# A change to a kernel

A Trainium2 kernel in raw Bass. Each change is traced through the code before it is run; then its result is given, and at the end why.

## The inputs

The reference program's inputs, by name, type and shape:

~~~text
L0_attn_x: float32 [8, 512, 512]
L0_attn_W: float32 [512, 512]
L0_attn_target_W: float32 [512, 512]
L0_attn_delta_W: float32 [512, 512]
L0_ffn_W_syn: float32 [2048, 512]
L0_ffn_b_syn: float32 [2048]
L0_ffn_W_out: float32 [512, 2048]
L0_ffn_b_out: float32 [512]
L0_ffn_gamma: float32 [512]
L0_ffn_beta: float32 [512]
~~~

## The kernel

This version passes the check below.

~~~python
import concourse.bass as bass
from concourse import mybir
from contextlib import ExitStack
FP32 = mybir.dt.float32
FP16 = mybir.dt.float16
I32 = mybir.dt.int32
ALU = mybir.AluOpType
ACT = mybir.ActivationFunctionType
P = 128
TOK, D, N = 4096, 512, 2048
TILES = TOK // P
PAIRS = TILES // 2
KD = D // P
KN = N // P
QB = 4
NQ = KN // QB
BANK = 512
HALF = N // 2
TOPK = max(1, int(N * (1.0 - 0.9)))
LN_EPS = 1e-5
X_SCALE = 512.0
H_LIMIT = 16384.0
ROUNDS = 5
SPREAD = 1.27
MIDDLE = TOPK - 4.5
SIGN_MID = 2 * MIDDLE - N
SLOPE = 0.9 / (2 * N * 0.1755)
DAMP = 0.4
T_MIN = 1e-18
LOWEST = -3.0e38
def postln_kernel(nc, x, xT, wT, dwT, w_synT, b_syn, w_outT, b_out, gamma, beta, out):
    ctx = ExitStack()
    with ctx:
        def sb(name, shape, dt=FP32):
            return ctx.enter_context(nc.sbuf_tensor(name, shape, dt))
        def pb(name, shape, dt=FP32):
            return ctx.enter_context(nc.psum_tensor(name, shape, dt))
        def sem(name):
            return ctx.enter_context(nc.semaphore(name))
        def sem2(name):
            return [sem(f"{name}{j}") for j in range(2)]
        ZS, XS = 3, 4
        zring = sb("zring", [P, ZS * 2 * N])
        w_sb = sb("w_sb", [P, N])
        h_sb = sb("h_sb", [P, 2 * N])
        junk = sb("junk", [P, 2, N], FP16)
        t_syn = sb("t_syn", [P, KD, N], FP16)
        t_out = sb("t_out", [P, KN, D], FP16)
        weff = sb("weff", [P, KD, D])
        bias_z = sb("bias_z", [P, N])
        bout_bc = sb("bout_bc", [P, D])
        gamma_bc = sb("gamma_bc", [P, D])
        beta_bc = sb("beta_bc", [P, D])
        xT_sb = sb("xT_sb", [P, KD, 2 * P])
        x_sb = sb("x_sb", [P, 2, D])
        u_sb = sb("u_sb", [P, 2, D])
        x1_sb = sb("x1_sb", [P, 2, D])
        x1b = sb("x1b", [P, XS * 2 * D])
        x1g = sb("x1g", [P, XS * 2 * D])
        x1hi = sb("x1hi", [P, 2, KD, P], FP16)
        x1lo = sb("x1lo", [P, 2, KD, P], FP16)
        hhi = sb("hhi", [P, NQ, QB, P], FP16)
        hlo = sb("hlo", [P, NQ, QB, P], FP16)
        r_sb = sb("r_sb", [P, 2, D])
        y_sb = sb("y_sb", [P, 2, D])
        ident = sb("ident", [P, P])
        ones = sb("ones", [P, P])
        place = sb("place", [P, 8])
        cst = sb("cst", [P, 2])
        st1, st2, st3 = (sb(f"st{k}", [P, 2, 6]) for k in (1, 2, 3))
        mv1, mv2, mv3 = (sb(f"mv{k}", [P, 2, 2]) for k in (1, 2, 3))
        rs1, rs2, rs3 = (sb(f"rs{k}", [P, 2, 2]) for k in (1, 2, 3))
        zsum = sb("zsum", [P, 2, 2])
        zsq = sb("zsq", [P, 2])
        tq = sb("tq", [P, 2, 8])
        negt = sb("negt", [P, 2])
        ngh = sb("ngh", [P, 2])
        dev = sb("dev", [P, 2, 2])
        signs = sb("signs", [P, 2])
        signs_fin = sb("signs_fin", [P, 2])
        t_fin = sb("t_fin", [P, 2])
        m8 = sb("m8", [P, 2, 8])
        pick = sb("pick", [P, 2, 8])
        hit = sb("hit", [P, 2])
        ok = sb("ok", [P, 2])
        thr = sb("thr", [P, 2])
        flag = sb("flag", [1, 1], I32)
        psyn = sb("psyn", [P, KD])
        pout = sb("pout", [P, 4])
        part = sb("part", [P, 2])
        sc = sb("sc", [P, 12])
        z_ps = pb("z_ps", [P, 2, HALF])
        tr_ps = [pb(f"tr_ps{k}", [P, BANK]) for k in range(2)]
        u_ps = pb("u_ps", [P, BANK])
        o_ps = pb("o_ps", [P, BANK])
        neg = x1b[:, 3 * 2 * D:3 * 2 * D + N // 2].bitcast(FP16)
        syn_in = [zring[:, k * N:(k + 1) * N] for k in range(KD)]
        out_in = [zring[:, (KD + k) * N:(KD + k + 1) * N] for k in range(2)] + \
                 [h_sb[:, k * N:(k + 1) * N] for k in range(2)]
        dw_in = w_sb[:, 0:KD * D].rearrange("p (k n) -> p k n", k=KD)
        x_loaded = sem("x_loaded")
        weff_loaded = sem("weff_loaded")
        syn_loaded = [sem(f"syn_loaded{k}") for k in range(KD)]
        out_loaded = [sem(f"out_loaded{k}") for k in range(4)]
        vec_loaded = sem("vec_loaded")
        bsyn_loaded = sem("bsyn_loaded")
        stored = sem("stored")
        consts_made = sem("consts_made")
        weff_made = sem("weff_made")
        abs_summed = sem("abs_summed")
        part_summed = sem("part_summed")
        sums_ready = sem("sums_ready")
        t_syn_made = sem("t_syn_made")
        t_out_made = sem("t_out_made")
        setup_step = sem("setup_step")
        pool_setup = sem("pool_setup")
        u_ready = sem("u_ready")
        u_read = sem("u_read")
        u_done = sem("u_done")
        ln1_bn = sem("ln1_bn")
        ln1_stats = sem("ln1_stats")
        ln1_rstd = sem("ln1_rstd")
        x1_ready = sem("x1_ready")
        x1_adds = sem("x1_adds")
        x1T_ready = sem("x1T_ready")
        x_hi = sem("x_hi")
        x_lo = sem("x_lo")
        z_ready = sem("z_ready")
        z_evac = sem("z_evac")
        squared = sem("squared")
        t_ready = sem2("t_ready")
        t_step = sem2("t_step")
        counted = sem2("counted")
        masked = sem("masked")
        max8_done = sem("max8_done")
        t_final = sem("t_final")
        selected = sem("selected")
        flag_ready = sem("flag_ready")
        flag_read = sem("flag_read")
        fb_step = sem("fb_step")
        h_ready = sem("h_ready")
        hT_ready = sem("hT_ready")
        h_hi = sem("h_hi")
        h_lo = sem("h_lo")
        m3_done = sem("m3_done")
        o_read = sem("o_read")
        ln2_bn = sem("ln2_bn")
        ln2_stats = sem("ln2_stats")
        ln2_rstd = sem("ln2_rstd")
        centred = sem("centred")
        v_done = sem("v_done")
        ln3_bn = sem("ln3_bn")
        ln3_stats = sem("ln3_stats")
        ln3_rstd = sem("ln3_rstd")
        y_ready = sem("y_ready")
        apart = sem("apart")
        eps_step = [sem(f"eps_step{k}") for k in range(3)]
        def wait(eng, s, value):
            if isinstance(value, int) and value <= 0:
                return
            eng.wait_ge(s, value)
        def wait_apart(eng, s, value):
            wait(eng, s, value)
            if not isinstance(value, int):
                eng.sem_inc(apart, 1)
        def zslot(pair, j):
            return (pair % ZS) * (2 * N) + j * N
        def xslot(pair, j):
            return (pair % XS) * (2 * D) + j * D
        def back(i, j, k):
            par = (j - k) % 2
            t = 2 * i + (j - k)
            if isinstance(t, int) and not 0 <= t < TILES:
                return None
            return i + (j - k - par) // 2, par, t
        def steps(eng, body, first, last, lag, ahead=0):
            lo, hi = -(-lag // 2), TILES // 2 - ahead
            for s in range(first, 2 * lo):
                body(s // 2, s % 2)
            with eng.Fori(lo, hi) as i:
                for j in range(2):
                    body(i, j)
            for s in range(2 * hi, last + 1):
                body(s // 2, s % 2)
        SQ, SX, SY, SS, SD, SN = 1, 2, 3, 4, 6, 7
        LAST = TILES - 1 + SN
        block = ctx.enter_context(nc.Block())
        @block.sync
        def _(sp):
            xT_v = xT.rearrange("(k p) t -> p k t", p=P)
            x_v = x.rearrange("(t p) d -> p t d", p=P)
            out_v = out.rearrange("(t p) d -> p t d", p=P)
            syn_v = w_synT.rearrange("(k p) n -> p k n", p=P)
            outw_v = w_outT.rearrange("(k p) d -> p k d", p=P)
            for k in range(KD):
                sp.dma_start(syn_in[k], syn_v[:, k, :]).then_inc(syn_loaded[k], 16)
            sp.dma_start(weff[:, :, :], wT.rearrange("(k p) n -> p k n", p=P)).then_inc(weff_loaded, 16)
            sp.dma_start(dw_in, dwT.rearrange("(k p) n -> p k n", p=P)).then_inc(weff_loaded, 16)
            def load(pair):
                wait_apart(sp, x_loaded, 32 * pair)
                wait_apart(sp, u_ready, 2 * pair)
                wait_apart(sp, u_read, 2 * pair)
                sp.dma_start(xT_sb[:, :, :], xT_v[:, :, bass.ds(pair * (2 * P), 2 * P)]).then_inc(x_loaded, 16)
                sp.dma_start(x_sb[:, :, :], x_v[:, bass.ds(pair * 2, 2), :]).then_inc(x_loaded, 16)
            load(0)
            sp.dma_start(bias_z[:, :], b_syn.rearrange("(a n) -> a n", a=1).broadcast_to([P, N]))\
                .then_inc(bsyn_loaded, 16)
            for dst, src in ((bout_bc, b_out), (gamma_bc, gamma), (beta_bc, beta)):
                sp.dma_start(dst[:, :], src.rearrange("(a n) -> a n", a=1).broadcast_to([P, D])).then_inc(vec_loaded, 16)
            for k in range(4):
                dst = out_in[k].rearrange("p (c d) -> p c d", d=D)
                sp.dma_start(dst, outw_v[:, QB * k:QB * (k + 1), :]).then_inc(out_loaded[k], 16)
            def body(i, j):
                if j == 1 and (not isinstance(i, int) or i + 1 < PAIRS):
                    load(i + 1)
                tile = back(i, j, SN)
                if tile:
                    _, par, t = tile
                    wait_apart(sp, y_ready, t + 1)
                    wait_apart(sp, stored, 16 * t)
                    sp.dma_start(out_v[:, bass.ds(t, 1), :], y_sb[:, par:par + 1, :]).then_inc(stored, 16)
            steps(sp, body, 0, LAST, SN + 1, ahead=1)
            sp.wait_ge(stored, 16 * TILES)
        @block.gpsimd
        def _(pool):
            g = nc.gpsimd
            g.memset(ident[:, :], 0.0).then_inc(pool_setup, 1)
            g.memset(ones[:, :], 1.0).then_inc(pool_setup, 1)
            g.memset(cst[:, 0:1], -0.5).then_inc(pool_setup, 1)
            g.memset(cst[:, 1:2], 0.5).then_inc(pool_setup, 1)
            for k in range(8):
                g.memset(place[:, k:k + 1], float(2 * (TOPK - 1 - k) - N)).then_inc(pool_setup, 1)
            pool.wait_ge(pool_setup, 12)
            g.affine_select(out=ident[:, :], in_=ident[:, :], compare_op=ALU.not_equal, fill=1.0, base=0,
                            pattern=[[-1, P]], channel_multiplier=1).then_inc(consts_made, 1)
            pool.wait_ge(consts_made, 1)
            def rstd(k, tile, stats, mv, rs, done, shift=True):
                _, j, t = tile
                e = 2 if shift else 1
                wait_apart(pool, stats, t + 1)
                g.tensor_scalar(rs[:, j, 1:2], mv[:, j, 1:2], LN_EPS, None, ALU.add).then_inc(eps_step[k], 1)
                wait(pool, eps_step[k], e * t + 1)
                ins = g.tensor_tensor(rs[:, j, 0:1], rs[:, j, 1:2], cst[:, 0:1], ALU.pow)
                if shift:
                    ins.then_inc(eps_step[k], 1)
                    wait_apart(pool, eps_step[k], e * t + 2)
                    ins = g.tensor_scalar(rs[:, j, 1:2], rs[:, j, 0:1], mv[:, j, 0:1], -1.0, ALU.mult, ALU.mult)
                ins.then_inc(done, 1)
            SHORT, LONG = 3, 6
            FIRST = 6
            LINKS = FIRST + SHORT + LONG * (ROUNDS - 2) + 1 + 2
            at = [0]
            def link(tile, ins):
                at[0] += 1
                ins.then_inc(t_step[tile[1]], 1)
                wait_apart(pool, t_step[tile[1]], LINKS * tile[0] + at[0])
            def first(tile):
                pair, j, t = tile
                at[0] = 0
                q = lambda c: tq[:, j, c:c + 1]
                wait_apart(pool, squared, t + 1)
                link(tile, g.tensor_scalar(q(1), zsum[:, j, 0:1], zsum[:, j, 1:2], 1.0 / N, ALU.add, ALU.mult))
                link(tile, g.tensor_tensor(q(2), q(1), q(1), ALU.mult))
                link(tile, g.tensor_scalar(q(3), zsq[:, j:j + 1], 1.0 / N, q(2), ALU.mult, ALU.subtract))
                link(tile, g.tensor_scalar(q(4), q(3), 0.0, None, ALU.max))
                link(tile, g.tensor_tensor(q(5), q(4), cst[:, 1:2], ALU.pow))
                link(tile, g.tensor_scalar(ngh[:, j:j + 1], q(5), -SLOPE, None, ALU.mult))
                g.tensor_scalar(negt[:, j:j + 1], q(5), -SPREAD, q(1), ALU.mult, ALU.subtract).then_inc(t_ready[j], 1)
            def update(tile, r):
                pair, j, t = tile
                at[0] = FIRST + (0 if r == 1 else SHORT + LONG * (r - 2))
                q = lambda c: tq[:, j, c:c + 1]
                new, old = dev[:, j, r % 2:r % 2 + 1], dev[:, j, (r + 1) % 2:(r + 1) % 2 + 1]
                wait_apart(pool, counted[j], ROUNDS * pair + r)
                link(tile, g.tensor_scalar(new, signs[:, j:j + 1], -SIGN_MID, None, ALU.add))
                if r > 1:
                    link(tile, g.tensor_tensor(q(0), new, old, ALU.mult))
                    link(tile, g.tensor_scalar(q(1), q(0), 0.0, -DAMP, ALU.is_lt, ALU.mult))
                    link(tile, g.tensor_scalar(ngh[:, j:j + 1], q(1), 1.0, ngh[:, j:j + 1], ALU.add, ALU.mult))
                link(tile, g.tensor_tensor(q(2), new, new, ALU.mult))
                link(tile, g.tensor_scalar(q(3), q(2), 8.5 ** 2, ngh[:, j:j + 1], ALU.is_gt, ALU.mult))
                ins = g.tensor_scalar(negt[:, j:j + 1], new, q(3), negt[:, j:j + 1], ALU.mult, ALU.add)
                if r == ROUNDS - 1:
                    link(tile, ins)
                    ins = g.tensor_scalar(negt[:, j:j + 1], negt[:, j:j + 1], -T_MIN, None, ALU.min)
                ins.then_inc(t_ready[j], 1)
            def final(tile):
                pair, j, t = tile
                at[0] = LINKS - 2
                q = lambda c: tq[:, j, c:c + 1]
                wait_apart(pool, counted[j], ROUNDS * (pair + 1))
                wait_apart(pool, selected, t - 1)
                g.tensor_scalar(t_fin[:, j:j + 1], negt[:, j:j + 1], -1.0, None, ALU.mult)
                link(tile, g.tensor_scalar(q(6), signs_fin[:, j:j + 1], -SIGN_MID, None, ALU.add))
                link(tile, g.tensor_tensor(q(7), q(6), q(6), ALU.mult))
                g.tensor_scalar(hit[:, j:j + 1], q(7), 7.5 ** 2, None, ALU.is_lt).then_inc(t_final, 1)
            def adds(tile):
                pair, j, t = tile
                wait_apart(pool, x1_ready, t + 1)
                wait_apart(pool, v_done, t - 2 * XS + 1)
                g.tensor_tensor(x1b[:, bass.ds(xslot(pair, j), D)], x1_sb[:, j, :], bout_bc[:, :], ALU.add)
                g.tensor_tensor(x1g[:, bass.ds(xslot(pair, j), D)], x1_sb[:, j, :], beta_bc[:, :], ALU.add)\
                    .then_inc(x1_adds, 1)
            def body(i, j):
                a, sq, X, Y, n = (back(i, j, k) for k in (0, SQ, SX, SY, SN))
                if Y:
                    update(Y, 3)
                if n:
                    rstd(1, n, ln2_stats, mv2, rs2, ln2_rstd, shift=False)
                if X:
                    update(X, 1)
                if a:
                    rstd(0, a, ln1_stats, mv1, rs1, ln1_rstd)
                if Y:
                    update(Y, 4)
                if n:
                    rstd(2, n, ln3_stats, mv3, rs3, ln3_rstd)
                if a:
                    if isinstance(i, int) and a[2] == 0:
                        pool.wait_ge(vec_loaded, 48)
                    adds(a)
                if X:
                    update(X, 2)
                if Y:
                    final(Y)
                if sq:
                    first(sq)
            steps(pool, body, 0, LAST, SN + 1)
        @block.scalar
        def _(act):
            for k in range(KD):
                act.wait_ge(syn_loaded[k], 16)
                wait(act, abs_summed, k - 1)
                nc.scalar.activation(junk[:, k % 2, :], syn_in[k], ACT.Abs, accum_out=psyn[:, k:k + 1])\
                    .then_inc(abs_summed, 1)
            def sum_out(k):
                act.wait_ge(out_loaded[k], 16)
                act.wait_ge(abs_summed, KD + k - 1)
                nc.scalar.activation(junk[:, k % 2, :], out_in[k], ACT.Abs, accum_out=pout[:, k:k + 1])\
                    .then_inc(abs_summed, 1)
            def square(tile):
                pair, j, t = tile
                if isinstance(t, int) and t < 2:
                    act.wait_ge(abs_summed, KD + 4)
                wait_apart(act, z_evac, 2 * t + 2)
                wait_apart(act, counted[j], ROUNDS * pair)
                nc.scalar.activation(junk[:, j, :], zring[:, bass.ds(zslot(pair, j), N)], ACT.Square,
                                     accum_out=zsq[:, j:j + 1]).then_inc(squared, 1)
            def count(tile, r):
                pair, j, t = tile
                wait_apart(act, t_ready[j], ROUNDS * pair + r + 1)
                if r == ROUNDS - 1:
                    wait_apart(act, selected, t - 1)
                dst = signs if r < ROUNDS - 1 else signs_fin
                nc.scalar.activation(junk[:, j, :], zring[:, bass.ds(zslot(pair, j), N)], ACT.Sign,
                                     bias=negt[:, j:j + 1], accum_out=dst[:, j:j + 1]).then_inc(counted[j], 1)
            def ln1_out(tile):
                _, j, t = tile
                act.wait_ge(ln1_rstd, t + 1)
                wait(act, x1T_ready, t - 1)
                wait(act, x1_adds, t - 1)
                nc.scalar.activation(x1_sb[:, j, :], u_sb[:, j, :], ACT.Identity, bias=rs1[:, j, 1:2],
                                     scale=rs1[:, j, 0:1]).then_inc(x1_ready, 1)
            def ln3_out(tile):
                _, j, t = tile
                act.wait_ge(ln3_rstd, t + 1)
                wait(act, stored, 16 * (t - 1))
                nc.scalar.activation(y_sb[:, j, :], r_sb[:, j, :], ACT.Identity, bias=rs3[:, j, 1:2],
                                     scale=rs3[:, j, 0:1]).then_inc(y_ready, 1)
            def hi_x(tile):
                _, j, t = tile
                wait(act, x1T_ready, t + 1)
                wait(act, z_ready, 2 * t - 2)
                nc.scalar.activation(x1hi[:, j, :, :], tr_ps[0][:, :].rearrange("p (k t) -> p k t", k=KD), ACT.Copy,
                                     scale=X_SCALE).then_inc(x_hi, 1)
            def hi_h(tile, q):
                _, j, t = tile
                wait(act, hT_ready, 4 * t + q + 1)
                wait(act, m3_done, 4 * t + q - 3)
                nc.scalar.activation(hhi[:, q, :, :], tr_ps[q % 2][:, :].rearrange("p (k t) -> p k t", k=QB),
                                     ACT.Copy).then_inc(h_hi, 1)
            def body(i, j):
                a, sq, X, Y, d, n = (back(i, j, k) for k in (0, SQ, SX, SY, SD, SN))
                if d:
                    hi_h(d, 0)
                    hi_h(d, 1)
                if X:
                    count(X, 0)
                if Y:
                    count(Y, 3)
                if d:
                    hi_h(d, 2)
                if d:
                    hi_h(d, 3)
                if a:
                    ln1_out(a)
                    hi_x(a)
                if n:
                    ln3_out(n)
                if X:
                    count(X, 1)
                if Y:
                    count(Y, 4)
                if isinstance(i, int) and a and a[2] in (0, 1):
                    sum_out(2 * a[2])
                    sum_out(2 * a[2] + 1)
                if sq:
                    square(sq)
                if X:
                    count(X, 2)
            steps(act, body, 0, LAST, SN + 1)
        @block.vector
        def _(dve):
            v = nc.vector
            nstep = [0]
            def link(ins):
                nstep[0] += 1
                ins.then_inc(setup_step, 1)
                dve.wait_ge(setup_step, nstep[0])
            dve.wait_ge(weff_loaded, 32)
            v.tensor_tensor(weff[:, :, :], weff[:, :, :], dw_in, ALU.add).then_inc(weff_made, 1)
            dve.wait_ge(abs_summed, KD)
            v.tensor_reduce(part[:, 0:1], psyn[:, :], mybir.AxisListType.X, ALU.add).then_inc(part_summed, 1)
            dve.wait_ge(sums_ready, 1)
            link(v.tensor_scalar(sc[:, 0:1], u_ps[:, 0:1], 1.0 / (N * D), None, ALU.mult))
            link(v.tensor_scalar(sc[:, 1:2], sc[:, 0:1], 1e-8, 0.5, ALU.add, ALU.mult))
            link(v.tensor_scalar(sc[:, 2:3], sc[:, 1:2], -1.0, None, ALU.mult))
            def ternary(dst, src, hi, lo, done, k):
                wait(dve, done, k)
                link(v.tensor_scalar(neg[:, :], src, lo, None, ALU.is_lt))
                v.scalar_tensor_tensor(dst, src, hi, neg[:, :], ALU.is_gt, ALU.subtract).then_inc(done, 1)
            def scaling():
                dve.wait_ge(bsyn_loaded, 16)
                link(v.tensor_reduce(sc[:, 3:4], bias_z[:, :], mybir.AxisListType.X, ALU.max))
                link(v.tensor_scalar(sc[:, 3:4], sc[:, 3:4], 0.0, None, ALU.max))
                link(v.scalar_tensor_tensor(sc[:, 4:5], sc[:, 0:1], float(D), sc[:, 3:4], ALU.mult, ALU.add))
                link(v.tensor_scalar(sc[:, 4:5], sc[:, 4:5], 1e-20, None, ALU.max))
                link(v.tensor_scalar(sc[:, 5:6].bitcast(I32), sc[:, 4:5].bitcast(I32), 0x7F800000, None,
                                     ALU.bitwise_and))
                link(v.reciprocal(sc[:, 6:7], sc[:, 5:6]))
                link(v.tensor_scalar(sc[:, 6:7], sc[:, 6:7], H_LIMIT, None, ALU.mult))
                link(v.tensor_scalar(bias_z[:, :], bias_z[:, :], sc[:, 6:7], None, ALU.mult))
                link(v.tensor_scalar(sc[:, 7:8], sc[:, 0:1], sc[:, 6:7], 1.0 / X_SCALE, ALU.mult, ALU.mult))
            def out_scale():
                dve.wait_ge(abs_summed, KD + 4)
                v.tensor_reduce(part[:, 1:2], pout[:, :], mybir.AxisListType.X, ALU.add).then_inc(part_summed, 1)
                dve.wait_ge(sums_ready, 2)
                link(v.tensor_scalar(sc[:, 8:9], o_ps[:, 0:1], 1.0 / (N * D), None, ALU.mult))
                link(v.tensor_scalar(sc[:, 9:10], sc[:, 8:9], 1e-8, 0.5, ALU.add, ALU.mult))
                link(v.tensor_scalar(sc[:, 10:11], sc[:, 9:10], -1.0, None, ALU.mult))
                link(v.tensor_scalar(sc[:, 11:12], sc[:, 5:6], sc[:, 8:9], 1.0 / H_LIMIT, ALU.mult, ALU.mult))
            def out_weights(k):
                ternary(t_out[:, QB * k:QB * (k + 1), :].rearrange("p c d -> p (c d)"), out_in[k],
                        sc[:, 9:10], sc[:, 10:11], t_out_made, k)
            def stats(st, src, step, tile):
                _, j, t = tile
                v.bn_stats(st[:, j, :], src).then_inc(step, 1)
            def aggr(st, mv, step, done, tile):
                _, j, t = tile
                wait_apart(dve, step, t + 1)
                v.bn_aggr(mv[:, j, :], st[:, j, :]).then_inc(done, 1)
            def ln1_add(tile):
                pair, j, t = tile
                dve.wait_ge(x_loaded, 32 * (pair + 1))
                dve.wait_ge(u_ready, t + 1)
                wait(dve, x1_ready, t - 1)
                v.tensor_tensor(u_sb[:, j, :], u_ps[:, :], x_sb[:, j, :], ALU.add).then_inc(u_read, 1)
            def lo_x(tile):
                _, j, t = tile
                dve.wait_ge(x_hi, t + 1)
                wait(dve, z_ready, 2 * t - 2)
                v.scalar_tensor_tensor(x1lo[:, j, :, :].rearrange("p k t -> p (k t)"), tr_ps[0][:, :], X_SCALE,
                                       x1hi[:, j, :, :].rearrange("p k t -> p (k t)"),
                                       ALU.mult, ALU.subtract).then_inc(x_lo, 1)
            def evac(tile, c):
                pair, j, t = tile
                dve.wait_ge(z_ready, 2 * t + c + 1)
                if c == 0:
                    wait(dve, t_ready[j], ROUNDS * (pair - 1) + 1)
                    wait(dve, h_ready, t - 2 * ZS + 1)
                v.scalar_tensor_tensor(zring[:, bass.ds(zslot(pair, j) + c * HALF, HALF)], z_ps[:, c, :],
                                       sc[:, 7:8], bias_z[:, c * HALF:(c + 1) * HALF], ALU.mult, ALU.add,
                                       accum_out=zsum[:, j, c:c + 1]).then_inc(z_evac, 1)
            def below(tile):
                pair, j, t = tile
                dve.wait_ge(t_final, t + 1)
                wait(dve, max8_done, t)
                z = zring[:, bass.ds(zslot(pair, j), N)]
                v.scalar_tensor_tensor(w_sb[:, :], z, t_fin[:, j:j + 1], z, ALU.is_le, ALU.mult).then_inc(masked, 1)
            def top8(tile):
                _, j, t = tile
                wait_apart(dve, masked, t + 1)
                v.max(out=m8[:, j, :], in_=w_sb[:, :]).then_inc(max8_done, 1)
            def select(tile):
                _, j, t = tile
                dve.wait_ge(max8_done, t + 1)
                v.scalar_tensor_tensor(ok[:, j:j + 1], m8[:, j, 0:1], t_fin[:, j:j + 1], hit[:, j:j + 1],
                                       ALU.is_lt, ALU.mult)
                wait(dve, h_ready, t - 1)
                v.scalar_tensor_tensor(pick[:, j, :], place[:, :], signs_fin[:, j:j + 1], m8[:, j, :],
                                       ALU.is_equal, ALU.mult, accum_out=thr[:, j:j + 1]).then_inc(selected, 1)
            def general(tile):
                pair, j, t = tile
                dve.wait_ge(flag_ready, t + 1)
                v.tensor_copy(flag[:, :], u_ps[0:1, 0:1]).then_inc(flag_read, 1)
                wait_apart(dve, flag_read, t + 1)
                good = dve.value_load(flag[0:1, 0:1], min_val=0, max_val=P)
                with dve.If(good != P):
                    v.tensor_copy(w_sb[:, :], zring[:, bass.ds(zslot(pair, j), N)])
                    dve.drain()
                    full, last = divmod(TOPK - 1, 8)
                    with dve.Fori(0, full):
                        v.max(out=m8[:, j, :], in_=w_sb[:, :])
                        dve.drain()
                        v.match_replace(out=w_sb[:, :], in_to_replace=m8[:, j, :], in_values=w_sb[:, :],
                                        imm_value=LOWEST)
                        dve.drain()
                    v.max(out=m8[:, j, :], in_=w_sb[:, :])
                    dve.drain()
                    v.tensor_scalar(thr[:, j:j + 1], m8[:, j, last:last + 1], 0.0, None, ALU.max)
                    dve.drain()
            def hidden(tile):
                pair, j, t = tile
                wait(dve, hT_ready, 4 * t - 4)
                dve.wait_ge(selected, t + 1)
                z = zring[:, bass.ds(zslot(pair, j), N)]
                v.scalar_tensor_tensor(h_sb[:, j * N:(j + 1) * N], z, thr[:, j:j + 1], z, ALU.is_ge, ALU.mult)\
                    .then_inc(h_ready, 1)
            def lo_h(tile, q):
                _, j, t = tile
                dve.wait_ge(h_hi, 4 * t + q + 1)
                wait(dve, m3_done, 4 * t + q - 3)
                v.tensor_tensor(hlo[:, q, :, :].rearrange("p k t -> p (k t)"), tr_ps[q % 2][:, :],
                                hhi[:, q, :, :].rearrange("p k t -> p (k t)"), ALU.subtract).then_inc(h_lo, 1)
            def ln2_add(tile):
                pair, j, t = tile
                dve.wait_ge(m3_done, 4 * t + 4)
                dve.wait_ge(x1_adds, t + 1)
                wait(dve, y_ready, t - 1)
                v.scalar_tensor_tensor(r_sb[:, j, :], o_ps[:, :], sc[:, 11:12],
                                       x1b[:, bass.ds(xslot(pair, j), D)], ALU.mult, ALU.add).then_inc(o_read, 1)
            def ln3_centre(tile):
                _, j, t = tile
                dve.wait_ge(ln2_stats, t + 1)
                v.scalar_tensor_tensor(r_sb[:, j, :], r_sb[:, j, :], mv2[:, j, 0:1], gamma_bc[:, :],
                                       ALU.subtract, ALU.mult).then_inc(centred, 1)
            def ln3_add(tile):
                pair, j, t = tile
                dve.wait_ge(centred, t + 1)
                dve.wait_ge(ln2_rstd, t + 1)
                v.scalar_tensor_tensor(r_sb[:, j, :], r_sb[:, j, :], rs2[:, j, 0:1],
                                       x1g[:, bass.ds(xslot(pair, j), D)], ALU.mult, ALU.add).then_inc(v_done, 1)
            for k in range(KD):
                ternary(t_syn[:, k, :], syn_in[k], sc[:, 1:2], sc[:, 2:3], t_syn_made, k)
            scaling()
            def body(i, j):
                a, e, S, d, n = (back(i, j, k) for k in (0, SQ, SS, SD, SN))
                if e:
                    evac(e, 1)
                if d:
                    lo_h(d, 0)
                    lo_h(d, 1)
                if a:
                    ln1_add(a)
                if n:
                    ln3_centre(n)
                if a:
                    dve.wait_ge(u_read, a[2] + 1)
                    stats(st1, u_sb[:, a[1], :], ln1_bn, a)
                if n:
                    ln3_add(n)
                if a:
                    aggr(st1, mv1, ln1_bn, ln1_stats, a)
                if d:
                    lo_h(d, 2)
                if n:
                    dve.wait_ge(v_done, n[2] + 1)
                    stats(st3, r_sb[:, n[1], :], ln3_bn, n)
                if d:
                    lo_h(d, 3)
                if n:
                    aggr(st3, mv3, ln3_bn, ln3_stats, n)
                if S:
                    below(S)
                if a:
                    lo_x(a)
                if S:
                    top8(S)
                if isinstance(i, int) and a and a[2] == 1:
                    out_scale()
                if isinstance(i, int) and a and 2 <= a[2] < 6:
                    out_weights(a[2] - 2)
                if S:
                    select(S)
                if d:
                    ln2_add(d)
                if a:
                    evac(a, 0)
                if d:
                    dve.wait_ge(o_read, d[2] + 1)
                    stats(st2, r_sb[:, d[1], :], ln2_bn, d)
                if S:
                    general(S)
                if d:
                    aggr(st2, mv2, ln2_bn, ln2_stats, d)
                if S:
                    hidden(S)
            steps(dve, body, 0, LAST, SN + 1)
        @block.tensor
        def _(pe):
            mm = nc.tensor.matmul
            def mm1(tile):
                pair, j, t = tile
                pe.wait_ge(x_loaded, 32 * (pair + 1))
                wait(pe, u_read, t)
                wait(pe, flag_read, t - SS)
                for k in range(KD):
                    last = mm(u_ps[:, :], xT_sb[:, k, j * P:(j + 1) * P], weff[:, k, :], start=k == 0, stop=k == KD - 1)
                last.then_inc(u_ready, 1)
            def t1(tile, d):
                _, j, t = tile
                pe.wait_ge(x1_ready, t + 1)
                if d:
                    pe.wait_ge(h_lo, 4 * d[2] + 3)
                else:
                    wait(pe, x_lo, t)
                for k in range(KD):
                    last = nc.tensor.transpose(tr_ps[0][:, k * P:(k + 1) * P], x1_sb[:, j, k * P:(k + 1) * P],
                                               ident[:, :])
                last.then_inc(x1T_ready, 1)
            def mm2(tile, c):
                _, j, t = tile
                pe.wait_ge(x_lo, t + 1)
                wait(pe, z_evac, 2 * t + c - 1)
                for k in range(KD):
                    for src in (x1hi, x1lo):
                        for b in range(HALF // BANK):
                            n0 = c * HALF + b * BANK
                            last = mm(z_ps[:, c, b * BANK:(b + 1) * BANK], src[:, j, k, :],
                                      t_syn[:, k, n0:n0 + BANK],
                                      start=k == 0 and src is x1hi, stop=k == KD - 1 and src is x1lo)
                last.then_inc(z_ready, 1)
            def t2(tile, q, a):
                _, j, t = tile
                if q == 0:
                    pe.wait_ge(h_ready, t + 1)
                    wait(pe, x_lo, t + SD if a else TILES)
                elif q == 1:
                    wait(pe, h_lo, 4 * t)
                else:
                    pe.wait_ge(h_lo, 4 * t + q - 1)
                for b in range(QB):
                    c0 = j * N + (QB * q + b) * P
                    last = nc.tensor.transpose(tr_ps[q % 2][:, b * P:(b + 1) * P], h_sb[:, c0:c0 + P], ident[:, :])
                last.then_inc(hT_ready, 1)
            def mm3(tile, q):
                _, j, t = tile
                pe.wait_ge(h_lo, 4 * t + q + 1)
                if q == 0:
                    wait(pe, o_read, t)
                for b in range(QB):
                    for src in (hhi, hlo):
                        last = mm(o_ps[:, :], src[:, q, b, :], t_out[:, QB * q + b, :],
                                  start=q == 0 and b == 0 and src is hhi,
                                  stop=q == NQ - 1 and b == QB - 1 and src is hlo)
                last.then_inc(m3_done, 1)
            def flags(tile, a):
                _, j, t = tile
                pe.wait_ge(selected, t + 1)
                wait(pe, u_read, t + SS + 1 if a else TILES)
                wait(pe, flag_read, t)
                mm(u_ps[0:1, 0:1], ones[:, 0:1], ok[:, j:j + 1], start=True, stop=True).then_inc(flag_ready, 1)
            pe.wait_ge(consts_made, 1)
            pe.wait_ge(part_summed, 1)
            mm(u_ps[:, 0:1], ones[:, :], part[:, 0:1], start=True, stop=True).then_inc(sums_ready, 1)
            pe.wait_ge(weff_made, 1)
            pe.wait_ge(setup_step, 1)
            def body(i, j):
                a, S, d = (back(i, j, k) for k in (0, SS, SD))
                if d:
                    t2(d, 0, a)
                    t2(d, 1, a)
                if a:
                    mm1(a)
                if d:
                    if isinstance(i, int) and d[2] == 0:
                        pe.wait_ge(t_out_made, 4)
                    mm3(d, 0)
                    t2(d, 2, a)
                    mm3(d, 1)
                    t2(d, 3, a)
                    mm3(d, 2)
                if a:
                    t1(a, d)
                if d:
                    mm3(d, 3)
                if a:
                    if isinstance(i, int) and a[2] == 0:
                        pe.wait_ge(t_syn_made, KD)
                    mm2(a, 0)
                if isinstance(i, int) and a and a[2] == 1:
                    pe.wait_ge(part_summed, 2)
                    mm(o_ps[:, 0:1], ones[:, :], part[:, 1:2], start=True, stop=True).then_inc(sums_ready, 1)
                if S:
                    flags(S, a)
                if a:
                    mm2(a, 1)
            steps(pe, body, 0, LAST, SN + 1)
_INS = ["x", "xT", "wT", "dwT", "w_synT", "b_syn", "w_outT", "b_out", "gamma", "beta"]
def kernel(L0_attn_x, L0_attn_W, L0_attn_target_W, L0_attn_delta_W, L0_ffn_W_syn, L0_ffn_b_syn, L0_ffn_W_out,
           L0_ffn_b_out, L0_ffn_gamma, L0_ffn_beta):
    import numpy as np
    import concourse.bacc as bacc
    from concourse.bass_utils import run_bass_kernel_spmd
    x = np.asarray(L0_attn_x)
    shape = x.shape
    x = x.reshape(TOK, D)
    host = {"x": x, "xT": x.T, "wT": np.asarray(L0_attn_W).T, "dwT": np.asarray(L0_attn_delta_W).T,
            "w_synT": np.asarray(L0_ffn_W_syn).T, "b_syn": np.asarray(L0_ffn_b_syn),
            "w_outT": np.asarray(L0_ffn_W_out).T, "b_out": np.asarray(L0_ffn_b_out),
            "gamma": np.asarray(L0_ffn_gamma), "beta": np.asarray(L0_ffn_beta)}
    nc = bacc.Bacc("TRN2", target_bir_lowering=False, num_devices=1)
    arrays, args = {}, []
    for name in _INS:
        a = np.ascontiguousarray(host[name])
        arrays[f"in_{name}"] = a
        args.append(nc.dram_tensor(f"in_{name}", a.shape, mybir.dt.from_np(a.dtype), kind="ExternalInput").ap())
    args.append(nc.dram_tensor("out_y", (TOK, D), FP32, kind="ExternalOutput").ap())
    postln_kernel(nc, *args)
    r = run_bass_kernel_spmd(nc, [arrays], core_ids=[0])
    return r.results[0]["out_y"].reshape(shape)
~~~

## The check

Each version is built for the chip and then run in the instruction-level simulator with its race detector on. The run must end, and the outputs must be finite and agree with the reference within bounds. A version can fail by a data race, a semaphore race, a deadlock, NaN or inf, wrong values, a read of memory that it has not written, or a refusal by the build. The simulator fills memory that was never written with NaN and refuses most reads of bytes that still belong to an earlier tile.

## Change 1, to the kernel above

~~~diff
--- before.py
+++ after.py
@@ -20,7 +20,7 @@
 LN_EPS = 1e-5
 X_SCALE = 512.0
 H_LIMIT = 16384.0
-ROUNDS = 5
+ROUNDS = 4
 SPREAD = 1.27
 MIDDLE = TOPK - 4.5
 SIGN_MID = 2 * MIDDLE - N
@@ -71,7 +71,10 @@
         mv1, mv2, mv3 = (sb(f"mv{k}", [P, 2, 2]) for k in (1, 2, 3))
         rs1, rs2, rs3 = (sb(f"rs{k}", [P, 2, 2]) for k in (1, 2, 3))
         zsum = sb("zsum", [P, 2, 2])
-        zsq = sb("zsq", [P, 2])
+        nsyn = sb("nsyn", [P, KD])
+        bst = sb("bst", [P, KD, 6])
+        bmv = sb("bmv", [P, 2])
+        start = sb("start", [P, 3])
         tq = sb("tq", [P, 2, 8])
         negt = sb("negt", [P, 2])
         ngh = sb("ngh", [P, 2])
@@ -88,7 +91,7 @@
         psyn = sb("psyn", [P, KD])
         pout = sb("pout", [P, 4])
         part = sb("part", [P, 2])
-        sc = sb("sc", [P, 12])
+        sc = sb("sc", [P, 16])
         z_ps = pb("z_ps", [P, 2, HALF])
         tr_ps = [pb(f"tr_ps{k}", [P, BANK]) for k in range(2)]
         u_ps = pb("u_ps", [P, BANK])
@@ -127,7 +130,9 @@
         x_lo = sem("x_lo")
         z_ready = sem("z_ready")
         z_evac = sem("z_evac")
-        squared = sem("squared")
+        nnz_summed = sem("nnz_summed")
+        sigma_var = sem("sigma_var")
+        sigma_step = sem("sigma_step")
         t_ready = sem2("t_ready")
         t_step = sem2("t_step")
         counted = sem2("counted")
@@ -247,7 +252,7 @@
                     ins = g.tensor_scalar(rs[:, j, 1:2], rs[:, j, 0:1], mv[:, j, 0:1], -1.0, ALU.mult, ALU.mult)
                 ins.then_inc(done, 1)
             SHORT, LONG = 3, 6
-            FIRST = 6
+            FIRST = 2
             LINKS = FIRST + SHORT + LONG * (ROUNDS - 2) + 1 + 2
             at = [0]
             def link(tile, ins):
@@ -258,14 +263,18 @@
                 pair, j, t = tile
                 at[0] = 0
                 q = lambda c: tq[:, j, c:c + 1]
-                wait_apart(pool, squared, t + 1)
-                link(tile, g.tensor_scalar(q(1), zsum[:, j, 0:1], zsum[:, j, 1:2], 1.0 / N, ALU.add, ALU.mult))
-                link(tile, g.tensor_tensor(q(2), q(1), q(1), ALU.mult))
-                link(tile, g.tensor_scalar(q(3), zsq[:, j:j + 1], 1.0 / N, q(2), ALU.mult, ALU.subtract))
-                link(tile, g.tensor_scalar(q(4), q(3), 0.0, None, ALU.max))
-                link(tile, g.tensor_tensor(q(5), q(4), cst[:, 1:2], ALU.pow))
-                link(tile, g.tensor_scalar(ngh[:, j:j + 1], q(5), -SLOPE, None, ALU.mult))
-                g.tensor_scalar(negt[:, j:j + 1], q(5), -SPREAD, q(1), ALU.mult, ALU.subtract).then_inc(t_ready[j], 1)
+                wait_apart(pool, z_evac, 2 * t + 2)
+                wait_apart(pool, counted[j], ROUNDS * pair)
+                link(tile, g.tensor_scalar(q(1), zsum[:, j, 0:1], zsum[:, j, 1:2], -1.0 / N, ALU.add, ALU.mult))
+                link(tile, g.tensor_copy(ngh[:, j:j + 1], start[:, 2:3]))
+                g.tensor_tensor(negt[:, j:j + 1], q(1), start[:, 1:2], ALU.add).then_inc(t_ready[j], 1)
+            def sigma():
+                pool.wait_ge(sigma_var, 1)
+                g.tensor_tensor(start[:, 0:1], sc[:, 14:15], cst[:, 1:2], ALU.pow).then_inc(sigma_step, 1)
+                pool.wait_ge(sigma_step, 1)
+                g.tensor_scalar(start[:, 1:2], start[:, 0:1], -SPREAD, None, ALU.mult).then_inc(sigma_step, 1)
+                g.tensor_scalar(start[:, 2:3], start[:, 0:1], -SLOPE, None, ALU.mult).then_inc(sigma_step, 1)
+                pool.wait_ge(sigma_step, 3)
             def update(tile, r):
                 pair, j, t = tile
                 at[0] = FIRST + (0 if r == 1 else SHORT + LONG * (r - 2))
@@ -303,8 +312,6 @@
                     .then_inc(x1_adds, 1)
             def body(i, j):
                 a, sq, X, Y, n = (back(i, j, k) for k in (0, SQ, SX, SY, SN))
-                if Y:
-                    update(Y, 3)
                 if n:
                     rstd(1, n, ln2_stats, mv2, rs2, ln2_rstd, shift=False)
                 if X:
@@ -312,7 +319,7 @@
                 if a:
                     rstd(0, a, ln1_stats, mv1, rs1, ln1_rstd)
                 if Y:
-                    update(Y, 4)
+                    update(Y, 3)
                 if n:
                     rstd(2, n, ln3_stats, mv3, rs3, ln3_rstd)
                 if a:
@@ -324,6 +331,8 @@
                 if Y:
                     final(Y)
                 if sq:
+                    if isinstance(i, int) and sq[2] == 0:
+                        sigma()
                     first(sq)
             steps(pool, body, 0, LAST, SN + 1)
         @block.scalar
@@ -338,14 +347,12 @@
                 act.wait_ge(abs_summed, KD + k - 1)
                 nc.scalar.activation(junk[:, k % 2, :], out_in[k], ACT.Abs, accum_out=pout[:, k:k + 1])\
                     .then_inc(abs_summed, 1)
-            def square(tile):
-                pair, j, t = tile
-                if isinstance(t, int) and t < 2:
-                    act.wait_ge(abs_summed, KD + 4)
-                wait_apart(act, z_evac, 2 * t + 2)
-                wait_apart(act, counted[j], ROUNDS * pair)
-                nc.scalar.activation(junk[:, j, :], zring[:, bass.ds(zslot(pair, j), N)], ACT.Square,
-                                     accum_out=zsq[:, j:j + 1]).then_inc(squared, 1)
+            def sum_nnz(k):
+                act.wait_ge(abs_summed, KD + 4)
+                act.wait_ge(t_syn_made, k + 1)
+                wait(act, nnz_summed, k - 1)
+                nc.scalar.activation(junk[:, k % 2, :], t_syn[:, k, :], ACT.Square, accum_out=nsyn[:, k:k + 1])\
+                    .then_inc(nnz_summed, 1)
             def count(tile, r):
                 pair, j, t = tile
                 wait_apart(act, t_ready[j], ROUNDS * pair + r + 1)
@@ -387,7 +394,7 @@
                 if X:
                     count(X, 0)
                 if Y:
-                    count(Y, 3)
+                    count(Y, 2)
                 if d:
                     hi_h(d, 2)
                 if d:
@@ -400,14 +407,13 @@
                 if X:
                     count(X, 1)
                 if Y:
-                    count(Y, 4)
+                    count(Y, 3)
                 if isinstance(i, int) and a and a[2] in (0, 1):
                     sum_out(2 * a[2])
                     sum_out(2 * a[2] + 1)
-                if sq:
-                    square(sq)
-                if X:
-                    count(X, 2)
+                if isinstance(i, int) and a and a[2] == 1:
+                    for k in range(KD):
+                        sum_nnz(k)
             steps(act, body, 0, LAST, SN + 1)
         @block.vector
         def _(dve):
@@ -449,6 +455,17 @@
                 link(v.tensor_scalar(sc[:, 9:10], sc[:, 8:9], 1e-8, 0.5, ALU.add, ALU.mult))
                 link(v.tensor_scalar(sc[:, 10:11], sc[:, 9:10], -1.0, None, ALU.mult))
                 link(v.tensor_scalar(sc[:, 11:12], sc[:, 5:6], sc[:, 8:9], 1.0 / H_LIMIT, ALU.mult, ALU.mult))
+            def spread():
+                for k in range(KD):
+                    v.bn_stats(bst[:, k, :], bias_z[:, k * BANK:(k + 1) * BANK]).then_inc(setup_step, 1)
+                    nstep[0] += 1
+                dve.wait_ge(setup_step, nstep[0])
+                link(v.bn_aggr(bmv[:, :], bst[:, :, :]))
+                dve.wait_ge(sums_ready, 3)
+                link(v.tensor_reduce(sc[:, 12:13], tr_ps[1][:, 0:KD], mybir.AxisListType.X, ALU.add))
+                link(v.tensor_scalar(sc[:, 13:14], sc[:, 7:8], sc[:, 7:8], X_SCALE * X_SCALE / N, ALU.mult, ALU.mult))
+                v.scalar_tensor_tensor(sc[:, 14:15], sc[:, 12:13], sc[:, 13:14], bmv[:, 1:2], ALU.mult, ALU.add)\
+                    .then_inc(sigma_var, 1)
             def out_weights(k):
                 ternary(t_out[:, QB * k:QB * (k + 1), :].rearrange("p c d -> p (c d)"), out_in[k],
                         sc[:, 9:10], sc[:, 10:11], t_out_made, k)
@@ -588,6 +605,7 @@
                     top8(S)
                 if isinstance(i, int) and a and a[2] == 1:
                     out_scale()
+                    spread()
                 if isinstance(i, int) and a and 2 <= a[2] < 6:
                     out_weights(a[2] - 2)
                 if S:
@@ -701,6 +719,8 @@
                 if isinstance(i, int) and a and a[2] == 1:
                     pe.wait_ge(part_summed, 2)
                     mm(o_ps[:, 0:1], ones[:, :], part[:, 1:2], start=True, stop=True).then_inc(sums_ready, 1)
+                    pe.wait_ge(nnz_summed, KD)
+                    mm(tr_ps[1][:, 0:KD], ones[:, :], nsyn[:, :], start=True, stop=True).then_inc(sums_ready, 1)
                 if S:
                     flags(S, a)
                 if a:
~~~

### Trace

1. The hunks, in order.
 - `ROUNDS` goes from 5 to 4.
 - `zsq` is dropped; `nsyn`, `bst`, `bmv`, `start` are added. `sc` grows from 12 to 16 columns.
 - Semaphore `squared` is dropped; `nnz_summed`, `sigma_var`, `sigma_step` are added.
 - Pool: `FIRST = 2`; `first` is rewritten to use `z_evac`, `counted`, `start`; `sigma()` is new.
 - Pool body: `update(Y, 4)` goes and `update(Y, 3)` takes its place; `sigma()` runs at `sq[2] == 0`.
 - Act: `square` is replaced by `sum_nnz`. The body has X counts 0,1 and Y counts 2,3.
 - Vector: `spread()` follows `out_scale()` at tile 1; it reads `tr_ps[1][:, 0:KD]`.
 - PE: a matmul of `nsyn` into `tr_ps[1]`, third increment of `sums_ready`.

2. Link arithmetic. `LINKS = 2 + 3 + 6*2 + 1 + 2 = 20`. `first` makes 2 links. `update` r=1 starts at 2 and makes 3 (to 5); r=2 makes 6 (to 11); r=3 makes 6 plus the extra one under `r == ROUNDS - 1` (to 18). `final` starts at `LINKS - 2` = 18 and makes 2, to 20. Pair 1 therefore begins at 20, and pair 15 ends at 320. Each wait equals the number of increments issued.

3. Round handshake for one tile of parity j. `t_ready[j]` gets 1 from `first` and 3 from the updates, 4 per pair. `counted[j]` gets 4: `count` r=0,1 at step t+2 and r=2,3 at step t+3. For pair 5, `count(·,2)` waits `t_ready` 23, which is `first` plus updates 1 and 2 above 20. `update(·,3)` waits `counted` 23, and `final` waits 24. All are reachable. `dev` alternates 1,0,1, and r=3 reads column 0, written by r=2.

4. Can in-order queues block on the new order? In step s, Act does X0, Y2, the last `hi_h`, `ln1_out`, `hi_x`, `ln3_out`, X1, Y3. Pool does rstd1, X1, rstd0, Y3, rstd2, adds, X2, final, first. Pool X1 needs Act X0; Pool Y3 needs Act Y2, whose input is Pool X2 of step s-1. Act `ln1_out` needs Pool rstd0, and `ln3_out` needs rstd2, which lies before `adds`. Pool X2 needs Act X1, and final needs Act Y3, fed by Pool Y3. No edge points backwards. `evac(t,0)` waits `ROUNDS * (pair - 1) + 1`, given by `first(t-2)` at Pool step t-1, a step earlier.

5. What went with `square`: its waits on `abs_summed` 8, `z_evac` and `counted[j]`. Does `count(·,0)` still see finished `zring` and free `junk`? It waits `t_ready[j]`, raised by `first` after `wait_apart(pool, z_evac, 2 * t + 2)` and `wait_apart(pool, counted[j], ROUNDS * pair)`. So both halves of z have landed, and all four counts of tile t-2 have released `junk[:, j]` and `negt[:, j]`. The two waits were moved, not lost.

6. `zsum`: the next writer, `evac(t+2, 0)`, waits `t_ready[j]` of `first(t)`. In `first` the q(1) instruction reads both sums and is linked before the `t_ready` increment. `signs` is read by `update(r)` before its `t_ready` increment, and rewritten only by the following count. `signs_fin` still has `selected >= t-1`. Closed.

7. `junk` in the setup. `sum_nnz(0)` waits `abs_summed` 8, so all `sum_out` writes are complete. `sum_nnz(2)` waits `nnz_summed` 1 and (3) waits 2, which protects each half. The first `count` into either half depends on `t_ready`, on Pool's `sigma()`, on `sigma_var`, on the vector's `sums_ready` 3, and on PE's `nnz_summed` 4. All four writes precede it.

8. Step 1 for deadlock. PE: mm1(1), t1(1), mm2(1,0) (needs `z_evac` 1, from step 0), `part_summed` 2, then `nnz_summed` 4. Act reaches `sum_nnz` after `ln1_out(1)`, `hi_x(1)` (needs t1(1), earlier on PE) and both sums; `t_syn_made` 4 was complete before the vector body. Vector: `evac(0,1)`, `ln1_add(1)`, `lo_x(1)`, `out_scale`, then `spread` waits `sums_ready` 3. PE needs nothing from the vector after `part_summed` 2 for that. Pool waits in `sigma()` only after rstd0 and adds of tile 1. `evac(0,1)` needs z_ready 2, given in step 0. No cycle.

9. `sums_ready` has only PE increments: 1, 2, 3. The third cannot stand in for the second, since matmuls complete in program order by the Trainium skill's TensorE page. `setup_step` takes four unlinked `bn_stats` increments; `nstep` counts each, and the wait is on the full sum before `bn_aggr`. `sigma_step` reaches 1, is waited, then 3, is waited. All waits are on complete totals.

10. Bank use. `tr_ps[1]` is otherwise first written by `t2(·,1)` at step 6. Does that overwrite race with the `tensor_reduce` read? PE's earlier `t2(d,0)` waits `h_ready` 1, incremented by `hidden(0)` on the vector at step 4, well after the linked reduce. The matmul writes columns 0 to 3 on 128 partitions with `start=True`; the reduce reads exactly those after `sums_ready` 3. No other engine is in that bank at the time. The vector instruction has one PSUM input, as the skill's PSUM page requires.

11. Operands and first writers. `nsyn` columns come from `sum_nnz`. `bst[:, k, :]` is filled from 512-element slices covering 2048. `bmv` is linked. `sc` 12 and 13 are linked before `sc` 14. `start` columns 0 to 2 are written by `sigma()` before tile 0's `first`. `bias_z` was scaled under a link before `spread`. Pool touches only SBUF; pow by `cst` 0.5 is the form the removed q(5) line used. `sc[:, 15]` is never read.

12. Space: the large tensors total 207,872 bytes per partition, the small ones with the new ones 808, so 208,680 against about 212,992. Rounding some thirty small tensors up to 32 bytes adds below 1 KiB. It fits.

13. Values. `t_syn` is in {-1,0,1}, so its squares sum to nonzeros, at most 2048 per cell. `sc[13]` = (sc7)² · 512²/N restores the unscaled weight factor squared over N; times nnz it is the variance of z for a unit-variance row, and the bias variance in the same scaling is added. `q(1)` is now minus the mean, and `negt = -mean - SPREAD*sigma` keeps the old sign. `start` 2 is `-SLOPE*sigma`, as `ngh` was.

14. Is one round fewer a wrong result? A row's count must fall in TOPK-8..TOPK-1, else `hit` is 0, the PE sum is below 128, and `general` computes the exact threshold by 25 rounds of max and replace plus a last max, with drains between. Its overwrites of `w_sb`, `m8`, `thr` follow `flag_ready`, which follows `selected`. A worse start costs time only. `T_MIN` is still applied at r=3, the last update.

15. Edges: `sigma`, `spread` and `sum_nnz` are guarded by `isinstance(i, int)`, and steps 0 to 7 are unrolled, so each runs once. Steps 32 to 38 drop tiles beyond 31 through `back`.

16. No fault was found. The riskiest new accesses are the `tr_ps[1]` read, closed by `dve.wait_ge(sums_ready, 3)` and later by `pe.wait_ge(h_ready, t + 1)`, and the reuse of `junk`/`negt` without `square`, closed by `wait_apart(pool, counted[j], ROUNDS * pair)`. A remaining doubt is the data-dependent fallback, which may be entered more often. The forecast is that the version passes.

Verdict before the run: it passes the check (chance of passing: 88 in 100).

### Result

The version passed the check. It also gave the right result on a Trainium2 chip.

## Why change 1 passed

A near version failed with a data race:

~~~text
PsumBankConflict: PSUM bank conflict (core 0): PE WRITE(o_ps) and the earlier DVE READ(o_ps) both use PSUM bank 7, partitions 0-31, and nothing orders them: the earlier instruction is DVE instruction #34 and engine PE is only synchronized with DVE instructions through #33.
Prior Instruction I-1678 : DVE TensorScalarPtr wait:S[sums_ready]>=2 out=[dt.float32@sc_set+8:[[16, 128], [1, 1]]] in=[dt.float32@o_ps_set:[[512, 128], [1, 1]], 0.00000095367431640625] op0=AluOpType.mult reverse0=False op1=AluOpType.bypass reverse1=False apply_transpose=False is_tensor_scalar_addr=False is_scalar_tensor_tensor=False is_tensor_tensor_scan=False negate_second_output=False  update:S[setup_step]++1
[cut]
~~~

From that version to this one:

~~~diff
--- before.py
+++ after.py
@@ -463,5 +463,5 @@
                 link(v.bn_aggr(bmv[:, :], bst[:, :, :]))
                 dve.wait_ge(sums_ready, 3)
-                link(v.tensor_reduce(sc[:, 12:13], o_ps[:, 8:8 + KD], mybir.AxisListType.X, ALU.add))
+                link(v.tensor_reduce(sc[:, 12:13], tr_ps[1][:, 0:KD], mybir.AxisListType.X, ALU.add))
                 link(v.tensor_scalar(sc[:, 13:14], sc[:, 7:8], sc[:, 7:8], X_SCALE * X_SCALE / N, ALU.mult, ALU.mult))
                 v.scalar_tensor_tensor(sc[:, 14:15], sc[:, 12:13], sc[:, 13:14], bmv[:, 1:2], ALU.mult, ALU.add)\
@@ -721,5 +721,5 @@
                     mm(o_ps[:, 0:1], ones[:, :], part[:, 1:2], start=True, stop=True).then_inc(sums_ready, 1)
                     pe.wait_ge(nnz_summed, KD)
-                    mm(o_ps[:, 8:8 + KD], ones[:, :], nsyn[:, :], start=True, stop=True).then_inc(sums_ready, 1)
+                    mm(tr_ps[1][:, 0:KD], ones[:, :], nsyn[:, :], start=True, stop=True).then_inc(sums_ready, 1)
                 if S:
                     flags(S, a)
~~~

The easiest place to break was the new reduction of `nsyn`. PE issues it right after the matmul into `o_ps[:, 0:1]`, and between the two it waits only `pe.wait_ge(nnz_summed, KD)`, which Act raises. The vector engine may still be executing `out_scale`'s read of `o_ps[:, 0:1]`, released by `sums_ready` 2.

The near version wrote `o_ps[:, 8:8 + KD]`. The message names that pair: the PE write and DVE instruction #34, with PE synchronized only through #33. That point likely comes from `part_summed` 2, raised by the reduction just before the read. Disjoint columns do not help. The deciding rule, from the message and from the Trainium skill's PSUM page, is that two engines must be ordered per bank and 32-partition quadrant.

The passing version writes `tr_ps[1][:, 0:KD]`, another bank with no earlier user. `dve.wait_ge(sums_ready, 3)` orders its read after the write. The next PE write there is `t2` of tile 0, q = 1, behind `pe.wait_ge(h_ready, t + 1)`. `hidden(0)` raises that semaphore on the vector engine, after the linked reduction. The next `o_ps` writes, in `mm3`, also come after that wait.

The trace in hindsight. Step 10 decided it: it closed the `tr_ps[1]` bank on both sides, though without contrasting it with the unfinished `o_ps` read. Steps 5 and 7 closed the waits lost with `square`.

One phrase is false. Step 13 says `sc[13]` "restores the unscaled weight factor". It removes only `X_SCALE`; the value is (sc[0]·sc[6])²/N, with the `H_LIMIT` scaling of `sc[6]` kept, as `bias_z` also has it. The conclusion about matching scales stands.

The counts in the other steps hold on recounting: 20 links per pair, 320 at the end, 25 rounds of replacement, 208,680 bytes before rounding. The pass settles that outputs agree; how often `general` runs is not shown.

To carry over. When an added matmul reduces into PSUM during setup, check by bank and quadrant, not by column, that PE waits for every other engine's earlier read or write there, or that the bank has no earlier user, and that the next access there by another engine, a read included, waits for the new read.
